# A change to a kernel

A Trainium2 kernel in raw Bass. Each change is traced through the code before it is run; then its result is given, and at the end why.

## The inputs

From the reference program:

~~~python
kernel_name = 'mk_decoder_postln_d2_seqx_r8_b56c59'
~~~

The reference program's inputs, by name, type and shape:

~~~text
x: float32 [16, 64, 128]
ctx_1024: float32 [16, 64, 128]
mask_Bx1x1xS2_ik0: int32 [16, 1, 1, 64]
L0_attn_wq: float32 [128, 128]
L0_attn_bq: float32 [128]
L0_attn_wk: float32 [128, 128]
L0_attn_bk: float32 [128]
L0_attn_wv: float32 [128, 128]
L0_attn_bv: float32 [128]
L0_attn_wp: float32 [128, 128]
L0_attn_bp: float32 [128]
L0_xattn_Wq: float32 [128, 128]
L0_xattn_bq: float32 [128]
L0_xattn_Wk: float32 [128, 128]
L0_xattn_bk: float32 [128]
L0_xattn_Wv: float32 [128, 128]
L0_xattn_bv: float32 [128]
L0_xattn_Wo: float32 [128, 128]
L0_xattn_bo: float32 [128]
L0_ffn_gate_w: float32 [8, 128]
L0_ffn_wg: float32 [8, 512, 128]
L0_ffn_wu: float32 [8, 512, 128]
L0_ffn_wd: float32 [8, 128, 512]
L1_attn_W_qkv: float32 [128, 3072]
L1_attn_W_out: float32 [1024, 128]
L1_xattn_Wq: float32 [128, 128]
L1_xattn_Wk: float32 [128, 128]
L1_xattn_Wv: float32 [128, 128]
L1_xattn_Wo: float32 [128, 128]
L1_ffn_W_fc: float32 [512, 128]
L1_ffn_ln_w: float32 [512]
L1_ffn_ln_b: float32 [512]
L1_ffn_W_proj: float32 [128, 512]
~~~

## The kernel

This version passes the check below. Parts that the changes do not touch are left out, as marked.

~~~python
from contextlib import ExitStack
import numpy as np
import concourse.bass as bass
from concourse import mybir
F32 = mybir.dt.float32
BF16 = mybir.dt.bfloat16
I32 = mybir.dt.int32
U32 = mybir.dt.uint32
ALU = mybir.AluOpType
ACT = mybir.ActivationFunctionType
AX = mybir.AxisListType
P = 128
BATCH, SEQ = 16, 64
NT = BATCH * SEQ // P
HEADS = 16
DH = 8
DW = 64
PAIRS = HEADS // 2
EXPERTS, INNER = 8, 512
# ... lines 20 to 25 left out
BLOCKS = (2 * BATCH * SEQ + 8 * (P - 1)) // P
# ... lines 27 to 29 left out
def bf16_parts(value):
    parts, rest = [], np.float32(value)
    for _ in range(3):
        bits = np.array(rest, np.float32).view(np.uint32)
        part = np.array(bits & np.uint32(0xFFFF0000), np.uint32).view(np.float32)
# ... lines 35 to 49 left out
    for col, fill in ((C_FILL0, -1e9), (C_FILL1, -1e12)):
        for j, part in enumerate(bf16_parts(fill * np.sqrt(DH))):
# ... lines 52 to 62 left out
def decoder_kernel(nc, A, out):
    with ExitStack() as ctx:
        def sb(name, shape, dt=F32):
            return ctx.enter_context(nc.sbuf_tensor(name, shape, dt))
        def sem(name):
            return ctx.enter_context(nc.semaphore(name))
        running = {}
        class Mark:
            def __init__(self, name, total=0):
                if name not in running:
                    running[name] = [sem(name), 0]
                self.sem, self.base = running[name]
                running[name][1] += total
            def at(self, n):
                return self.sem, self.base + n
# ... lines 78 to 82 left out
        PS = ctx.enter_context(nc.psum_tensor("banks", [P, 8, BANK], F32))
        B_S, B_PT, B_Y, B_OX, B_K, B_Q = 0, 2, 4, 5, 6, 7
        cst = sb("cst", [P, C_END])
        X = sb("X", [P, NT, P])
        XR = sb("XR", [P, NT, P])
        XT = sb("XT", [P, NT * P])
# ... lines 89 to 91 left out
        PT = sb("PT", [P, 2, PAIRS, P])
# ... lines 93 to 139 left out
        before = sb("before", [P, NT + 1, EXPERTS], BF16)
# ... lines 141 to 153 left out
        routed = nc.dram_tensor("routed_rows", (ROWS, P), F32, kind="Internal").ap()
        ident = cst[:, C_ID:C_ID + P]
        def region(start, size, pattern=None, **k):
            v = U[:, start:start + size]
            return v.rearrange(pattern, **k) if pattern else v
        RAWW = region(0, 1536, "p (w f) -> p w f", w=12)
        CTXR = region(1536, 1024, "p (t f) -> p t f", t=NT)
        mki = region(2560, 1024).bitcast(I32).rearrange("p (t k) -> p t k", t=NT)
        mri = U[0:6, 3584:4096].bitcast(I32).rearrange("p (t k) -> p t k", t=NT)
        RAW = region(4096, 6144, "p (n w i) -> p n w i", n=4, w=3)
        SG = PR[:, 0, :].rearrange("p (k t) -> p k t", k=2)
        HF = PR[:, 1, :].rearrange("p (k t) -> p k t", k=2)
        HT = PT[:, 1].rearrange("p r q -> p (r q)").rearrange("p (n c t) -> p n c t", n=2, c=CH)
        LB = PT[:, 0, 0:4]
# ... lines 168 to 174 stand in the diff
        FH = region(0, 1024, "p (n i) -> p n i", n=2)
        FN = region(1024, 1024, "p (n i) -> p n i", n=2)
        FT = region(2048, 1024, "p (n c t) -> p n c t", n=2, c=CH)
        s_id = sem("identity_loaded")
        s_cst = sem("cst_loaded")
# ... lines 180 to 185 left out
        s_raw = [sem("expert_weights_loaded_%d" % n) for n in range(4)]
# ... lines 187 to 195 left out
        s_z = sem("blocks_zeroed")
        s_tern = sem("ternary_weights_made")
        s_out = sem("output_stored")
        s_rt = sem("routing_constants_made")
        s_zt = sem("zero_tile_made")
# ... lines 201 to 206 stand in the diff
                  "L0_xattn_Wq", "L0_xattn_Wk", "L0_xattn_Wv", "L0_xattn_Wo",
                  "L1_xattn_Wq", "L1_xattn_Wk", "L1_xattn_Wv", "L1_xattn_Wo"]
        block = ctx.enter_context(nc.Block())
        class Transposes:
            def __init__(self, name, groups, banks):
                self.groups, self.banks = groups, banks
                self.mm, self.copied = sem(name + "_transposed"), [sem(name + "_copied_act"), sem(name + "_copied_dve")]
            def pe(self, pe, some=None):
                for g in some or range(len(self.groups)):
# ... lines 216 to 221 left out
                    bank = self.banks[g % len(self.banks)]
                    for n, (src, k) in enumerate(blocks):
                        m = pe.transpose(PS[:, bank, n * P:n * P + k], src, ident[0:k, 0:k])
                    m.then_inc(self.mm, 1)
            def copies(self, eng, part, some=None):
                for g in some or range(len(self.groups)):
                    if g % 2 != part:
                        continue
                    _, blocks, dst = self.groups[g]
                    eng.wait_ge(self.mm, g + 1)
                    src = PS[:, self.banks[g % len(self.banks)], 0:sum(k for _, k in blocks)]
                    if part == 0:
                        eng.activation(dst, src, ACT.Copy).then_inc(self.copied[0], 1)
                    else:
                        eng.tensor_copy(dst, src).then_inc(self.copied[1], 1)
            def done(self, eng, n=None):
                n = len(self.groups) if n is None else n
                eng.wait_ge(self.copied[0], (n + 1) // 2)
                if n > 1:
                    eng.wait_ge(self.copied[1], n // 2)
        def x_group(g):
            return ([(s_id, 16), (s_x[g], 16)], [(X[:, 4 * g + j, :], P) for j in range(4)], XT[:, BANK * g:BANK * (g + 1)])
# ... lines 244 to 253 left out
        class Norm:
            def __init__(self, name):
# ... lines 256 to 260 left out
                self.ln = Mark("normed", NT)
# ... lines 262 to 272 left out
            def apply(self, dve, i, src):
                dve.wait_ge(*self.rstd.at(i + 1))
                dve.tensor_scalar(X[:, i, :], src, mv[:, i % 2, 0:1], rstd[:, i % 2, :],
                                  ALU.subtract, ALU.mult).then_inc(self.ln.sem, 1)
                dve.wait_ge(*self.ln.at(i + 1))
        class Stage:
# ... lines 279 to 297 stand in the diff
                pe.transpose(PS[:, B_OX, 2 * P:3 * P], X[:, i, :], ident).then_inc(self.norm.xmm.sem, 1)
            def x_act(self, act, job):
                i = job.i
                act.wait_ge(*self.norm.xmm.at(i + 1))
                act.activation(XT[:, i * P:(i + 1) * P], PS[:, B_OX, 2 * P:3 * P], ACT.Copy).then_inc(self.norm.xev.sem, 1)
            def r_dve(self, dve, job):
                i = job.i
                dve.wait_ge(*self.o_mm.at(i + 1))
                res = X
                if self.row is not None:
                    res = XR
                    dve.wait_ge(*self.res.at(i + 1))
                dve.tensor_tensor(R[:, i % 2, :], PS[:, B_OX, P:2 * P], res[:, i, :], ALU.add).then_inc(self.norm.r.sem, 1)
# ... lines 311 to 316 left out
            def max_dve(self, dve, job):
                i, n = job.i, job.n
                dve.wait_ge(*self.s_mm.at(i + 1))
                s = PS[:, B_S:B_S + 2, :].rearrange("q g (h k) -> q (g h) k", k=SEQ)
                dve.tensor_reduce(mx[:, n % 2, :], s, AX.X, ALU.max).then_inc(self.max.sem, 1)
                dve.wait_ge(*self.max.at(i + 1))
                if job.ago(2):
                    dve.wait_ge(*job.ago(2).p_used())
                if self.wide:
                    o = PR[:, n % 2, :].rearrange("q (u a k) -> q a u k", a=2, k=SEQ)
                    dve.tensor_tensor(o, s.rearrange("q (a u) k -> q a u k", a=2),
                                      bc(mx[:, n % 2, :].rearrange("q (a u) -> q a u", a=2), 3, SEQ),
                                      ALU.subtract).then_inc(self.sub.sem, 1)
                else:
                    dve.tensor_tensor(PR[:, n % 2, :].rearrange("q (h k) -> q h k", k=SEQ), s,
                                      bc(mx[:, n % 2, :], 2, SEQ), ALU.subtract).then_inc(self.sub.sem, 1)
            def exp_act(self, act, job):
                act.wait_ge(*self.sub.at(job.i + 1))
                p = PR[:, job.n % 2, :]
                act.activation(p, p, ACT.Exp, scale=self.scale).then_inc(self.exp.sem, 1)
            def t_pe(self, pe, job):
                i, n = job.i, job.n
                pe.wait_ge(*(self.share if self.wide else self.exp).at(i + 1))
                for m in range(2):
                    if job.before:
                        pe.wait_ge(*job.before.pt_read(m))
# ... lines 343 to 345 left out
            def pt_act(self, act, job):
                i, n = job.i, job.n
                if job.ago(2):
                    act.wait_ge(*job.ago(2).pt_used())
                for m in range(2):
                    act.wait_ge(*self.t_mm.at(2 * i + m + 1))
                    act.activation(PT[:, n % 2, 4 * m:4 * m + 4, :].rearrange("p r q -> p (r q)"),
                                   PS[:, B_PT + m, :], ACT.Copy).then_inc(self.pt.sem, 1)
            def p_used(self, i):
                return self.t_mm.at(2 * i + 2)
            def pt_read(self, i, m):
                return self.pt.at(2 * i + m + 1)
            def s_read(self, i):
                return self.sub.at(i + 1)
        class Narrow(Stage):
            def __init__(self, name, w, src, rope=False, bias=None, fill=None, row=None, next_row=None):
                self.w, self.src, self.rope, self.bias, self.fill = w, src, rope, bias, fill
# ... lines 363 to 369 left out
                self.max, self.sub, self.exp = Mark("row_max_made", NT), Mark("max_subtracted", NT), Mark("exponentials_made", NT)
                self.t_mm, self.pt, self.pv = Mark("p_transposed", 2 * NT), Mark("pT_copied", 2 * NT), Mark("v_weighed", NT)
                self.rec, self.yn, self.y_mm = Mark("reciprocals_made", NT), Mark("y_normalized", NT), Mark("y_transposed", NT)
                self.yt, self.o_mm = Mark("yT_copied", NT), Mark("y_projected", NT)
                self.norm = Norm(name)
                self.norm.xr = Mark("bias_added", NT if next_row is not None else 0)
# ... lines 376 to 379 left out
            def qk_read(self, i):
                return [(self.tmpk if self.rope else self.k_ready).at(i + 1), (self.tmpq if self.rope else self.q_ready).at(i + 1)]
            def qk_pe(self, pe, job):
                i = job.i
                if self.input is not None:
                    pe.wait_ge(*self.input.xev.at(i + 1))
# ... lines 386 to 394 stand in the diff
            def v_pe(self, pe, job):
                i = job.i
                if job.ago(3):
                    pe.wait_ge(*job.ago(3).y_read())
                if job.before and not job.before.stage.wide:
                    for s in job.before.v_read():
                        pe.wait_ge(*s)
                for b in range(2):
                    for a in range(2):
                        m = pe.matmul(PS[64 * a:64 * a + 64, B_Y, 384 + 64 * b:448 + 64 * b],
                                      self.src[:, SEQ * (2 * i + b):SEQ * (2 * i + b + 1)],
                                      WT[:, self.w + 2, :].rearrange("f (r a d) -> f a r d", a=2, d=DH)[:, a],
                                      start=True, stop=True)
                m.then_inc(self.v_mm.sem, 1)
            def s_pe(self, pe, job):
                i, n = job.i, job.n
# ... lines 411 to 416 stand in the diff
                    for g in range(2):
                        f = slice(64 * g, 64 * g + 64)
                        pe.matmul(PS[q, B_S + g, :], QS[f, n % 3, q], KB[f, n % 2, b].rearrange("p h k -> p (h k)"),
                                  start=True, stop=False)
                for g in range(2):
                    o = PS[:, B_S + g, :].rearrange("q (h k) -> q h k", h=8)
                    if self.fill is None:
                        m = pe.matmul(o, idb[:, :], bc(caus[:, :], 1, 8), start=False, stop=True)
                    else:
                        m = pe.matmul(o, fills[:, self.fill, :], bc(mrb[:, i, :], 1, 8), start=False, stop=True)
                m.then_inc(self.s_mm.sem, 1)
            def va_pe(self, pe, job):
                i, n = job.i, job.n
                pe.wait_ge(*self.pt.at(2 * i + 2))
                pe.wait_ge(*self.v_ready.at(i + 1))
                if job.after2:
                    for s in job.after2.v_read():
                        pe.wait_ge(*s)
                if job.before:
                    pe.wait_ge(*job.before.y_read())
                w = 2 * (DH + 1)
                for r in range(PAIRS):
                    for b in range(2):
                        m = pe.matmul(PS[64 * b:64 * b + 64, B_Y, w * r:w * (r + 1)], PT[:, n % 2, r, 64 * b:64 * b + 64],
                                      VB[:, n % 3, r, b].rearrange("p a e -> p (a e)"), start=True, stop=True)
                m.then_inc(self.pv.sem, 1)
            def v_read(self, i):
                return [self.v_ready.at(i + 1)]
            def y_pe(self, pe, job):
                i, n = job.i, job.n
                pe.wait_ge(*self.yn.at(i + 1))
                if job.ago(2):
# ... lines 449 to 456 stand in the diff
                pe.matmul(PS[:, B_OX, P:2 * P], yT[:, job.n % 2, :], WT[:, self.w + 3, :],
                          start=True, stop=True).then_inc(self.o_mm.sem, 1)
            def qk_act(self, act, job):
                i, n, ab = job.i, job.n, self.bias
                if ab == 1 and i == 0:
                    act.wait_ge(s_b[1], 16 * NB)
                if self.rope:
                    for qk, bank, s, d in ((1, B_K, self.k_mm, self.tmpk), (0, B_Q, self.q_mm, self.tmpq)):
# ... lines 465 to 468 left out
                        act.activation(TMP[:, n % 2, 2 * (1 - qk):2 * (1 - qk) + 2, :].rearrange("p b k -> p (b k)"),
                                       PS[:, bank, 0:P], ACT.Identity, bias=qkb[:, ab, qk:qk + 1]).then_inc(d.sem, 1)
                    return
                act.wait_ge(*self.q_mm.at(i + 1))
                if job.ago(3):
                    act.wait_ge(*job.ago(3).stage.s_mm.at(job.ago(3).i + 1))
                if ab is None:
# ... lines 476 to 479 left out
            def v_act(self, act, job):
                i, n = job.i, job.n
                act.wait_ge(*self.v_mm.at(i + 1))
                act.wait_ge(s_z, 5)
                if job.ago(3):
                    act.wait_ge(*job.ago(3).pt_used())
                for a in range(2):
                    rows = slice(64 * a, 64 * a + 64)
                    m = act.activation(VB[rows, n % 3, :, :, a, 0:DH].rearrange("p r b d -> p b r d"),
                                       PS[rows, B_Y, 384:512].rearrange("p (b r d) -> p b r d", b=2, d=DH), ACT.Copy)
                m.then_inc(self.v_ready.sem, 1)
            def y_act(self, act, job):
                i, n = job.i, job.n
                act.wait_ge(*self.y_mm.at(i + 1))
                if i >= 2:
                    act.wait_ge(*self.o_mm.at(i - 1))
# ... lines 496 to 500 left out
            def qk_dve(self, dve, job):
# ... lines 502 to 524 left out
                if job.ago(2):
                    dve.wait_ge(*job.ago(2).kt_used())
# ... lines 527 to 529 left out
                else:
                    m = dve.scalar_tensor_tensor(kt, PS[:, B_K, 0:P], qkb[:, ab, 1:2], mk[:, i, :], ALU.add, ALU.mult)
# ... lines 532 to 534 left out
            def y_dve(self, dve, job):
                i, n = job.i, job.n
                dve.wait_ge(*self.pv.at(i + 1))
                y = PS[:, B_Y, 0:(DH + 1) * HEADS].rearrange("q (h e) -> q h e", e=DH + 1)
# ... lines 539 to 544 left out
            def blocks_pool(self, pool, job):
                i, n = job.i, job.n
                pool.wait_ge(*self.k_ready.at(i + 1))
                if job.ago(2):
                    pool.wait_ge(*job.ago(2).kb_used())
                for b in range(2):
                    pool.tensor_tensor(KB[:, n % 2, b], bc(KT[:, n % 2, b, :], 1, 8),
                                       bc(cst[:, C_HEAD:C_HEAD + 8], 2, SEQ), ALU.mult).then_inc(self.kb.sem, 1)
            def kb_used(self, i):
                return self.s_mm.at(i + 1)
            def cos_pool(self, pool, job):
                if self.rope:
# ... lines 557 to 560 left out
                    pool.tensor_tensor(TC[:, n % 2], TMP[:, n % 2], bc(cst[:, C_COS:C_COS + SEQ], 1, 4), ALU.mult)\
                        .then_inc(self.cosd.sem, 1)
                    pool.tensor_tensor(XR[:, i, :], X[:, i, :], rowb[:, 0, :], ALU.add).then_inc(self.res.sem, 1)
            def bias_pool(self, pool, job):
                if self.next_row is not None:
                    i = job.i
                    if i == 0 and self.next_row == 2:
                        pool.wait_ge(*fc.bias.at(1))
                    elif i == 0:
# ... lines 570 to 576 stand in the diff
                self.scale, self.row = float(DW) ** -0.5, None
                self.f_mm, self.f_act, self.f_dve = Mark("wide_projected"), Mark("wide_copied_act"), Mark("wide_copied_dve")
                self.s_mm = Mark("scored", NT)
                self.max, self.sub, self.exp = Mark("row_max_made", NT), Mark("max_subtracted", NT), Mark("exponentials_made", NT)
# ... lines 581 to 616 stand in the diff
                return B_K + f % 2
            def weights_pe(self, pe):
                for g in range(2):
                    for k in range(4):
                        m = pe.transpose(PS[:, g, P * k:P * (k + 1)], WQKV[:, 2, P * (4 * g + k):P * (4 * g + k + 1)], ident)
                    m.then_inc(self.wv_mm.sem, 1)
            def products_pe(self, pe):
# ... lines 624 to 626 left out
                for g in range(2):
                    for k in range(4):
                        for a in range(2):
                            rows, u = slice(64 * a, 64 * a + 64), 4 * g + k
                            m = pe.matmul(PS[:, 2 - 2 * g + a, P * k:P * (k + 1)], WVT[rows, u, :], WOUT[rows, u, :],
                                          start=True, stop=True)
                    m.then_inc(self.vo_mm.sem, 1)
            def weights_copy(self, eng, part):
                eng.wait_ge(*self.wv_mm.at(part + 1))
                self.copy(eng, part, WVT[:, 4 * part:4 * part + 4, :].rearrange("p u f -> p (u f)"), PS[:, part, :])\
                    .then_inc(self.wv_cp[part].sem, 1)
            def products_copy(self, eng, part):
                for g in range(2):
                    eng.wait_ge(*self.vo_mm.at(g + 1))
                    self.copy(eng, part, WVO[:, part, 4 * g:4 * g + 4, :].rearrange("p u f -> p (u f)"), PS[:, 2 - 2 * g + part, :])\
                        .then_inc(self.vo_cp[part].sem, 1)
            def qkw_pe(self, pe, job):
# ... lines 644 to 647 left out
                        pe.wait_ge(*c.at(2))
                for f in range(4):
                    bank = self.fill(pe, self.qk_fill(i) + f)
                    for k in range(4):
                        u = 4 * (f % 2) + k
# ... lines 653 to 676 stand in the diff
                        for b in range(2):
                            m = pe.matmul(PS[64 * b:64 * b + 64, B_S + a, SEQ * u:SEQ * (u + 1)],
# ... lines 679 to 698 stand in the diff
                i, n = job.i, job.n
                if i >= 2:
                    eng.wait_ge(*self.s_mm.at(i - 1))
                for k in range(4):
                    f = self.qk_fill(i) + k
# ... lines 704 to 719 stand in the diff
                pool.wait_ge(*self.rec.at(i + 1))
                p = PR[:, n % 2, :].rearrange("q (h k) -> q h k", k=SEQ)
                pool.tensor_tensor(p, p, bc(rs[:, n % 2, :], 2, SEQ), ALU.mult).then_inc(self.share.sem, 1)
            def sum_dve(self, dve, job):
                i, n = job.i, job.n
                dve.wait_ge(*self.exp.at(i + 1))
                s = PR[:, n % 2, :].rearrange("q (h k) -> q h k", k=SEQ)
                dve.tensor_reduce(mx[:, n % 2, :], s, AX.X, ALU.add).then_inc(self.sum.sem, 1)
# ... lines 728 to 731 left out
        class Ternary(Stage):
            def __init__(self, name):
# ... lines 734 to 741 left out
                self.t_mm, self.ht, self.o_mm = Mark("hidden_transposed"), Mark("hiddenT_copied"), Mark("ternary_projected")
                self.norm = Norm(name)
            def s_read(self, i):
                return self.gelu.at(i + 1)
            def magnitudes(self, dve):
                dve.wait_ge(s_fc, 64)
                for n in range(2):
                    dve.tensor_reduce(gam[:, n:n + 1], FCW[:, n].rearrange("p c f -> p (c f)"), AX.X, ALU.add,
# ... lines 750 to 786 left out
            def s_pe(self, pe, job):
# ... lines 788 to 791 left out
                if i < 2:
                    pe.wait_ge(*job.ago(i + 1).s_read())
# ... lines 794 to 799 left out
            def pt_act(self, act, job):
# ... lines 801 to 803 left out
            def exp_act(self, act, job):
# ... lines 805 to 808 left out
                act.activation(FH[:, i % 2, :], PS[:, B_S + i % 2, :], ACT.Gelu).then_inc(self.gelu.sem, 1)
# ... lines 810 to 829 left out
            def va_pe(self, pe, job):
                i = job.i
                pe.wait_ge(*self.n.at(i + 1))
                if i >= 2:
                    pe.wait_ge(*self.ht.at(i - 1))
                else:
                    pe.wait_ge(*job.ago(i + 1).pt_read(i))
                for c in range(CH):
                    m = pe.transpose(PS[:, B_PT + i % 2, P * c:P * (c + 1)], FN[:, i % 2, P * c:P * (c + 1)], ident)
                m.then_inc(self.t_mm.sem, 1)
            def ya_act(self, act, job):
                i = job.i
                act.wait_ge(*self.t_mm.at(i + 1))
                if i >= 2:
                    act.wait_ge(*self.o_mm.at(i - 1))
                act.activation(FT[:, i % 2].rearrange("p c t -> p (c t)"), PS[:, B_PT + i % 2, :], ACT.Copy).then_inc(self.ht.sem, 1)
            def o_pe(self, pe, job):
                i = job.i
                pe.wait_ge(*self.ht.at(i + 1))
                if job.before:
                    pe.wait_ge(*job.before.r_read())
                if job.ago(2) and job.ago(2).stage is not self:
                    pe.wait_ge(*job.ago(2).x_read())
                for c in range(CH):
                    m = pe.matmul(PS[:, B_OX, P:2 * P], FT[:, i % 2, c, :], FCT[:, 1, c, :], start=(c == 0), stop=(c == CH - 1))
                m.then_inc(self.o_mm.sem, 1)
            def x_pe(self, pe, job):
                pass
            def x_act(self, act, job):
                pass
        class Tile:
            def __init__(self, stage, i, n, stream):
                self.stage, self.i, self.n, self.stream = stage, i, n, stream
            def ago(self, k):
                return self.stream[self.n - k] if self.n >= k else None
            @property
            def before(self):
                return self.ago(1)
            @property
            def after(self):
                return self.stream[self.n + 1] if self.n + 1 < len(self.stream) else None
            @property
            def after2_any(self):
                return self.stream[self.n + 2] if self.n + 2 < len(self.stream) else None
            @property
            def after2(self):
                t = self.after2_any
                return t if t and not isinstance(t.stage, Ternary) and not t.stage.wide else None
# ... lines 878 to 883 left out
            def s_read(self):
                return self.stage.s_read(self.i)
            def y_read(self):
                return self.stage.y_read(self.i)
            def v_read(self):
                return self.stage.v_read(self.i)
# ... lines 890 to 893 left out
            def x_read(self):
                return self.stage.norm.xev.at(self.i + 1)
            def r_read(self):
                return self.stage.norm.r.at(self.i + 1)
        def stream_of(*stages):
            tiles = []
            for st in stages:
                for i in range(NT):
                    tiles.append(Tile(st, i, len(tiles), tiles))
            return tiles
        DEPTH = 6
# ... lines 905 to 912 stand in the diff
            for j in range(len(tiles) + DEPTH):
                a = at(tiles, j - 2)
                if a:
                    a.stage.s_pe(pe, a)
                y = at(tiles, j - 5)
                if y:
                    y.stage.y_pe(pe, y)
                b = at(tiles, j - 1)
                if b:
                    b.stage.qkw_pe(pe, b)
                b = at(tiles, j)
                after_v = a and a.stage.wide
                if b and not after_v:
                    b.stage.qk_pe(pe, b)
                if a:
                    a.stage.v_pe(pe, a)
                extra(pe, j, False)
                t, v = at(tiles, j - 3), at(tiles, j - 4)
                if v and v.stage.wide:
                    v.stage.va_pe(pe, v)
                if t:
                    t.stage.t_pe(pe, t)
                if v:
                    v.stage.ty_pe(pe, v)
                first_v = v and not v.stage.wide and y and y.stage.wide
                if first_v:
                    v.stage.va_pe(pe, v)
                if y:
                    y.stage.o_pe(pe, y)
                if v and not first_v and not v.stage.wide:
                    v.stage.va_pe(pe, v)
# ... lines 944 to 947 left out
                x = turned(tiles, j)
# ... lines 949 to 951 left out
        def stream_act(act, tiles, extra):
            for j in range(len(tiles) + DEPTH):
                y = at(tiles, j - 5)
                if y:
                    y.stage.y_act(act, y)
                b, q, v = at(tiles, j), at(tiles, j - 1), at(tiles, j - 2)
                if q:
                    q.stage.qkw_copies(act, 0, q)
                after_v = v and v.stage.wide
# ... lines 961 to 973 stand in the diff
                if w:
                    w.stage.ya_act(act, w)
                if v and not hidden:
                    v.stage.exp_act(act, v)
                if b and after_v:
                    b.stage.qk_act(act, b)
                x = turned(tiles, j)
                if x:
                    x.stage.x_act(act, x)
                extra(act, j, True)
        def stream_dve(dve, tiles, extra):
            for j in range(len(tiles) + DEPTH):
                y = at(tiles, j - 5)
                if y:
                    y.stage.y_dve(dve, y)
                t, x = at(tiles, j - 3), turned(tiles, j)
# ... lines 990 to 994 left out
                if t and not hidden:
                    t.stage.sum_dve(dve, t)
                v = at(tiles, j - 2)
                if v:
                    v.stage.max_dve(dve, v)
# ... lines 1000 to 1007 stand in the diff
                    w.stage.ya_dve(dve, w)
                r = summed(tiles, j)
                if r:
                    r.stage.r_dve(dve, r)
                if hidden:
# ... lines 1013 to 1016 left out
        def stream_pool(pool, tiles, extra):
            for j in range(len(tiles) + DEPTH):
                t = at(tiles, j - 3)
                if t:
                    t.stage.shares_pool(pool, t)
                b = at(tiles, j - 1)
                if b:
                    b.stage.blocks_pool(pool, b)
                b = at(tiles, j)
# ... lines 1026 to 1029 left out
                r = summed(tiles, j)
                if r:
                    r.stage.rsqrt_pool(pool, r)
                x = turned(tiles, j)
# ... lines 1034 to 1038 left out
        class Routed:
# ... lines 1040 to 1057 left out
            def weights_pe(self, pe, g):
                e, w = g // 3, g % 3
                if w == 0:
                    pe.wait_ge(s_raw[e % 4], 48 * (e // 4 + 1))
# ... lines 1062 to 1065 left out
                else:
                    pe.wait_ge(*pre[-1].s_read())
# ... lines 1068 to 1089 left out
            def choose(self, dve, k):
# ... lines 1091 to 1105 left out
                for t in range(lo, hi):
# ... lines 1107 to 1110 left out
                    dve.tensor_tensor(before[:, t + 1, :], before[:, t, :], chosen[:, t, :], ALU.add).then_inc(self.bef.sem, 1)
            def rank_bank(self, k):
                return B_K if k == len(GROUPS) - 1 else B_Q
            def rank_pe(self, pe, k):
# ... lines 1115 to 1120 left out
                bank = self.rank_bank(k)
# ... lines 1122 to 1129 left out
            def place(self, dve, k):
# ... lines 1131 to 1138 left out
                dve.tensor_reduce(posf[:, lo:hi, :], pm[:, 0:n], AX.X, ALU.add).then_inc(self.posf.sem, 1)
# ... lines 1140 to 1149 left out
            def map_dve(self, dve):
# ... lines 1151 to 1161 left out
                dve.tensor_reduce(count, full, AX.X, ALU.add).then_inc(mark.sem, 1)
# ... lines 1163 to 1166 left out
                dve.tensor_reduce(end, upto, AX.X, ALU.add).then_inc(mark.sem, 1)
# ... lines 1168 to 1170 left out
                dve.tensor_reduce(which, past[:, :, 0:7], AX.X, ALU.add).then_inc(mark.sem, 1)
# ... lines 1172 to 1175 left out
                dve.tensor_reduce(skip, past, AX.X, ALU.add).then_inc(mark.sem, 1)
# ... lines 1177 to 1187 left out
            def rows_sp(self, sp):
                sp.wait_ge(*self.map.at(12))
# ... lines 1190 to 1192 left out
                sp.wait_ge(s_sc, 16 * 2 * NT)
                def load(j):
                    if j >= 4:
                        sp.wait_ge(*self.xt_mm.at(j - 3))
                    sp.dma_start(XG[:, j % 4, :], routed[bass.ds(at[j], P), :]).then_inc(s_xg[j % 4], 16)
                for j in range(4):
                    load(j)
                for j in range(BLOCKS):
                    if j + 4 < BLOCKS:
                        load(j + 4)
                    sp.wait_ge(*self.ycp.at(j + 1))
                    sp.dma_start(routed[bass.ds(at[j], P), :], YS[:, j % 3, :]).then_inc(s_ys[j % 3], 16)
            def block_pe(self, pe, j):
                pe.wait_ge(s_xg[j % 4], 16 * (j // 4 + 1))
# ... lines 1207 to 1259 left out
            def pe(self, pe):
# ... lines 1261 to 1288 left out
                pe.wait_ge(*self.silu.at(BLOCKS))
                wide.weights_pe(pe)
                pe.wait_ge(*self.xgt.at(BLOCKS))
                fct.pe(pe, [0])
                pe.wait_ge(*self.ycp.at(BLOCKS))
                fct.pe(pe, [1])
                pe.wait_ge(*self.mul.at(BLOCKS))
# ... lines 1296 to 1345 left out
            def pool(self, pool):
                self.scatter(pool, len(GROUPS) - 1)
                pool.wait_ge(s_xg[0], 16)
# ... lines 1349 to 1351 left out
                for k in range(3):
                    pool.wait_ge(s_ys[k], 16 * len(range(k, BLOCKS, 3)))
# ... lines 1354 to 1387 left out
            def apply(self, dve, t):
                norm = self.norm
                dve.wait_ge(*norm.rstd.at(t + 1))
                dve.tensor_scalar(X[:, t, :], R[:, t % 2, :], mv8[:, t, 0:1], rstd8[:, t, :],
                                  ALU.subtract, ALU.mult).then_inc(norm.ln.sem, 1)
            def x_pe(self, pe, t):
                norm = self.norm
                pe.wait_ge(*norm.ln.at(t + 1))
                if t >= 1:
                    pe.wait_ge(*norm.xev.at(t))
                pe.transpose(PS[:, B_OX, 2 * P:3 * P], X[:, t, :], ident).then_inc(norm.xmm.sem, 1)
            def x_act(self, act, t):
                norm = self.norm
                act.wait_ge(*norm.xmm.at(t + 1))
                act.activation(XT[:, t * P:(t + 1) * P], PS[:, B_OX, 2 * P:3 * P], ACT.Copy).then_inc(norm.xev.sem, 1)
# ... lines 1403 to 1406 left out
        moe = Routed(a1.norm)
        wide = Wide("wide")
        wide.input = moe.norm
# ... lines 1410 to 1471 left out
        def post_pe(pe, j, late):
            for t in TURNED.get((j, late), ()):
                moe.x_pe(pe, t)
            if j == 4 and not late:
                pe.wait_ge(*moe.norm.xev.at(NT))
# ... lines 1477 to 1487 left out
        def load_biases(eng, b):
            w, o = (("L0_attn_b", "p"), ("L0_xattn_b", "o"))[b]
            for n, x in enumerate("qk"):
                eng.dma_start(qkb[:, b, n:n + 1], A[w + x].rearrange("(p o) -> p o", o=1)).then_inc(s_b[b], 16)
            eng.dma_start(bvc[:, b:b + 1], A[w + "v"].rearrange("(p o) -> p o", o=1)).then_inc(s_b[b], 16)
            eng.dma_start(rowb[:, b, :], A[w + o].partition_broadcast(P)).then_inc(s_b[b], 16)
        @block.sync
        def _(sp):
            def load(dst, src, s, **k):
                sp.dma_start(dst, src, **k).then_inc(s, 16)
            x = A["x"].rearrange("(t b) s f -> (b s) t f", b=2)
            load(X[:, 0:4, :], x[:, 0:4], s_x[0])
            for n in range(4):
                load(RAWW[:, n, :], A[WNAMES[n]], s_w0)
            load_biases(sp, 0)
            load(X[:, 4:8, :], x[:, 4:8], s_x[1])
# ... lines 1504 to 1507 left out
            load_biases(sp, 1)
            mask = A["mask_Bx1x1xS2_ik0"].rearrange("(t b) x y k -> b (x y) t k", b=2)
            load(mki.rearrange("p t (b k) -> p t b k", b=2),
                 A["mask_Bx1x1xS2_ik0"].rearrange("(t b) x y k -> (x y) t b k", b=2).to_broadcast([P, NT, 2, SEQ]), s_m)
            for j in range(3):
                load(mri[2 * j:2 * j + 2, :, :], mask[:, 0], s_m)
            def load_expert(e):
                for w, name in enumerate(("L0_ffn_wg", "L0_ffn_wu")):
                    load(RAW[:, e % 4, w].rearrange("p (c h) -> p c h", c=CH),
                         A[name][e].rearrange("(c i) h -> i c h", c=CH), s_raw[e % 4])
                load(RAW[:, e % 4, 2], A["L0_ffn_wd"][e], s_raw[e % 4])
# ... lines 1519 to 1525 left out
            sp.wait_ge(s_zt, 1)
            load(routed.rearrange("(p r) f -> p r f", p=P), bc(zero[:, :], 1, ROWS // P), s_zr)
            weights.done(sp)
            later.done(sp)
            sp.wait_ge(s_mk0, 2)
            sp.wait_ge(s_mk, 1)
            load(U[:, 0:3 * HEADS * DW], A["L1_attn_W_qkv"], s_wide)
            for e in range(4, EXPERTS):
# ... lines 1534 to 1539 stand in the diff
                sp.dma_start(out_v[:, i, :], X[:, i, :]).then_inc(s_out, 16)
            sp.wait_ge(s_out, 16 * NT)
        @block.gpsimd
        def _(pool):
            pool.memset(half[:, :], -0.5).then_inc(s_half, 1)
            pool.memset(zero[:, :], 0.0).then_inc(s_zt, 1)
# ... lines 1546 to 1548 left out
            for b in range(2):
                for a in range(2):
                    pool.tensor_copy(VB[:, :, :, b, a, DH], bc(cst[:, C_HALF + a:C_HALF + a + 1], 1, 3).to_broadcast([P, 3, PAIRS]))\
# ... lines 1552 to 1557 left out
            moe.pool(pool)
            stream_pool(pool, post, no_pool)
        @block.scalar
        def _(act):
# ... lines 1562 to 1566 left out
            moe.act(act)
# ... lines 1568 to 1570 left out
        def _(dve):
# ... lines 1572 to 1574 left out
            dve.tensor_copy(caus[:, :], cst[:, C_CAUSAL:C_CAUSAL + SEQ]).then_inc(s_bf, 1)
# ... lines 1576 to 1581 left out
            dve.memset(before[:, 0, :], 0.0).then_inc(s_rt, 1)
# ... lines 1583 to 1606 left out
~~~

## The check

Each version is built for the chip and then run in the instruction-level simulator with its race detector on. The run must end, and the outputs must be finite and agree with the reference within bounds. A version can fail by a data race, a semaphore race, a deadlock, NaN or inf, wrong values, a read of memory that it has not written, or a refusal by the build. The simulator fills memory that was never written with NaN and refuses most reads of bytes that still belong to an earlier tile.

## Change 1, to the kernel above

~~~diff
--- before.py
+++ after.py
@@ -168,7 +168,8 @@
         FA = PT[:, 0].rearrange("p (n c) q -> p n (c q)", n=2)
         WRAW = region(0, 3072, "p (m c) -> p c m", c=3)
         QK = region(0, 4096, "p (n c u t) -> p n c u t", n=2, c=2, u=PAIRS)
-        VW = region(4096, 6144, "p (n b u f) -> p n b u f", n=3, b=2, u=PAIRS)
+        XS = region(4096, 1024, "p (t f) -> p t f", t=NT)
+        PX = region(5120, 4096, "p (n a u b q) -> p n a u b q", n=2, a=2, u=PAIRS, b=2)
         WFREE = WALL[:, 0:3, :, :].rearrange("p e w i -> p (e w i)")
         WVT = WFREE[:, 0:1024].rearrange("p (u f) -> p u f", u=PAIRS)
         WVO = WFREE[:, 1024:3072].rearrange("p (a u f) -> p a u f", a=2, u=PAIRS)
@@ -201,6 +202,7 @@
         s_zr = sem("routed_rows_zeroed")
         s_sc = sem("tokens_scattered")
         s_xg = [sem("routed_tokens_loaded_%d" % k) for k in range(4)]
+        s_xs = sem("halves_exchanged")
         s_ys = [sem("expert_outputs_stored_%d" % k) for k in range(3)]
         s_yg = [sem("expert_outputs_gathered_%d" % t) for t in range(NT)]
         WNAMES = ["L0_attn_wq", "L0_attn_wk", "L0_attn_wv", "L0_attn_wp",
@@ -279,19 +281,18 @@
             def none(self, eng, job):
                 pass
             qk_pe = qkw_pe = v_pe = s_pe = t_pe = va_pe = ty_pe = vb_pe = y_pe = o_pe = x_pe = none
-            qk_act = v_act = pt_act = y_act = exp_act = x_act = ya_act = none
+            qk_act = v_act = pt_act = y_act = exp_act = x_act = ya_act = first_weighed_act = none
             y_dve = ya_dve = sum_dve = max_dve = qk_dve = none
             blocks_pool = cos_pool = hidden_pool = bias_pool = shares_pool = none
             wide = False
             def qkw_copies(self, eng, part, job):
                 pass
-            vw_copies = qkw_copies
             def x_pe(self, pe, job):
                 i = job.i
                 pe.wait_ge(*self.norm.ln.at(i + 1))
                 if i + 1 < NT:
                     pe.wait_ge(*self.norm.r.at(i + 2))
-                elif job.after is not None and not self.wide:
+                elif job.after is not None:
                     pe.wait_ge(*job.after.stage.norm.r.at(1))
                 if i >= 1:
                     pe.wait_ge(*self.norm.xev.at(i))
@@ -386,9 +387,6 @@
                 if job.before:
                     for s in job.before.stage.qk_read(job.before.i):
                         pe.wait_ge(*s)
-                if job.ago(2) and job.ago(2).stage.wide:
-                    for s in job.ago(2).v_read():
-                        pe.wait_ge(*s)
                 for bank, w, src, s in ((B_K, 1, self.src, self.k_mm), (B_Q, 0, XT, self.q_mm)):
                     pe.matmul(PS[:, bank, 0:P], WT[:, self.w + w, :], src[:, P * i:P * (i + 1)],
                               start=True, stop=True).then_inc(s.sem, 1)
@@ -411,6 +409,9 @@
                 pe.wait_ge(*self.q_ready.at(i + 1))
                 if job.before:
                     pe.wait_ge(*job.before.s_read())
+                if job.ago(3) and job.ago(3).stage.wide:
+                    for s in job.ago(3).stage.px_read(job.ago(3).i, 1):
+                        pe.wait_ge(*s)
                 for b in range(2):
                     pe.wait_ge(*self.kb.at(2 * i + b + 1))
                     q = slice(64 * b, 64 * b + 64)
@@ -449,8 +450,6 @@
                     pe.wait_ge(*job.ago(2).x_read())
                 if job.before:
                     pe.wait_ge(*job.before.r_read())
-                    if job.before.stage.wide:
-                        pe.wait_ge(*job.before.x_read())
                 pe.transpose(PS[:, B_OX, 0:P], ysb[:, n % 2, :], ident).then_inc(self.y_mm.sem, 1)
             def o_pe(self, pe, job):
                 pe.wait_ge(*self.yt.at(job.i + 1))
@@ -570,7 +569,7 @@
                         pool.wait_ge(s_b[1], 16 * NB)
                     pool.wait_ge(*self.norm.ln.at(i + 1))
                     pool.tensor_tensor(XR[:, i, :], X[:, i, :], rowb[:, self.next_row, :], ALU.add).then_inc(self.norm.xr.sem, 1)
-        DVE_FILLS = [0, 0, 0, 1, 0, 1, 0, 1]
+        DVE_FILLS = [0, 0, 0, 1]
         class Wide(Stage):
             wide = True
             def __init__(self, name):
@@ -581,36 +580,30 @@
                 self.sum, self.rec = Mark("wide_summed", NT), Mark("reciprocals_made", NT)
                 self.share = Mark("shares_made", NT)
                 self.t_mm, self.pt = Mark("p_transposed", 2 * NT), Mark("pT_copied", 2 * NT)
+                self.px_mm = Mark("x_weighed", 2 * NT)
+                self.px_cp = [Mark("weighed_x_copied_act", 2 * NT), Mark("weighed_x_copied_dve", 2 * NT)]
                 self.o_mm = Mark("y_projected", NT)
                 self.wv_mm, self.wv_cp = Mark("wide_v_weights_transposed"), [Mark("wide_v_weights_copied_act"), Mark("wide_v_weights_copied_dve")]
                 self.vo_mm, self.vo_cp = Mark("wide_v_weights_projected"), [Mark("wide_products_copied_act"), Mark("wide_products_copied_dve")]
                 self.norm = Norm(name)
             def pt_used(self, i):
-                return self.o_mm.at(i + 1)
+                return self.px_mm.at(2 * i + 2)
             def y_read(self, i):
-                return self.norm.r.at(i + 1)
+                return self.sub.at(i + 1)
             def kt_used(self, i):
                 return self.s_mm.at(i + 1)
             kb_used = kt_used
-            def v_read(self, i):
-                return self.fills_read(self.v_fill(i) + 3)
+            def px_read(self, i, b):
+                return [c.at(2 * i + b + 1) for c in self.px_cp]
             def by(self, f):
-                return DVE_FILLS[self.kind(f)]
-            def kind(self, f):
-                if f < 4:
-                    return f
-                if f < 8 * NT - 4:
-                    return (f - 4) % 8
-                return 4 + f % 4
+                return DVE_FILLS[f % 4]
             def fills_read(self, f):
                 d = sum(self.by(k) for k in range(f + 1))
                 return [self.f_act.at(f + 1 - d), self.f_dve.at(d)]
             def qk_read(self, i):
                 return self.fills_read(self.qk_fill(i) + 3)
             def qk_fill(self, i):
-                return 8 * i - 4 if i else 0
-            def v_fill(self, i):
-                return 8 * i + 8 if i < NT - 1 else 8 * NT - 4
+                return 4 * i
             def fill(self, pe, f):
                 if f >= 2:
                     pe.wait_ge(*self.fills_read(f - 2)[self.by(f - 2)])
@@ -653,24 +646,63 @@
                         m = pe.matmul(PS[:, bank, P * k:P * (k + 1)], WQKV[:, f // 2, P * u:P * (u + 1)],
                                       XT[:, P * i:P * (i + 1)], start=True, stop=True)
                     m.then_inc(self.f_mm.sem, 1)
-            def v_pe(self, pe, job):
-                i = job.i
-                for f in range(4):
-                    b, g = f // 2, f % 2
-                    bank = self.fill(pe, self.v_fill(i) + f)
-                    if f == 0 and job.after and not job.after.stage.wide:
-                        for s in job.after.stage.qk_read(job.after.i):
-                            pe.wait_ge(*s)
+            def weigh_pe(self, pe, job, b):
+                i, n = job.i, job.n
+                if b == 0:
+                    pe.wait_ge(*self.pt.at(2 * i + 2))
+                    pe.wait_ge(s_xs, 32 * (i + 1))
+                    pe.wait_ge(*job.after2_any.s_read())
+                else:
+                    for s in self.px_read(i, 0):
+                        pe.wait_ge(*s)
+                for a in range(2):
+                    rows = slice(64 * a, 64 * a + 64)
+                    m = pe.matmul(PS[:, B_S + a, :], (X if a == b else XS)[rows, i, :],
+                                  PT[rows, n % 2, :, 64 * b:64 * b + 64], start=True, stop=True)
+                m.then_inc(self.px_mm.sem, 1)
+            def va_pe(self, pe, job):
+                self.weigh_pe(pe, job, 0)
+            def ty_pe(self, pe, job):
+                self.weigh_pe(pe, job, 1)
+            def weighed_copy(self, eng, part, job, b):
+                i, n = job.i, job.n
+                if i >= 2 and b == 0:
+                    eng.wait_ge(*self.o_mm.at(i - 1))
+                eng.wait_ge(*self.px_mm.at(2 * i + b + 1))
+                self.copy(eng, part, PX[:, n % 2, part, :, b, :], PS[:, B_S + part, :].rearrange("p (u q) -> p u q", u=PAIRS))\
+                    .then_inc(self.px_cp[part].sem, 1)
+            def v_act(self, act, job):
+                pass
+            def first_weighed_act(self, act, job):
+                self.weighed_copy(act, 0, job, 0)
+            def ya_act(self, act, job):
+                self.weighed_copy(act, 0, job, 1)
+            def ya_dve(self, dve, job):
+                for b in range(2):
+                    self.weighed_copy(dve, 1, job, b)
+            def o_pe(self, pe, job):
+                i, n = job.i, job.n
+                for s in self.px_read(i, 1):
+                    pe.wait_ge(*s)
+                if job.before:
+                    pe.wait_ge(*job.before.r_read())
+                if job.ago(2):
+                    pe.wait_ge(*job.ago(2).x_read())
+                for u in range(PAIRS):
                     for a in range(2):
-                        m = pe.matmul(PS[64 * a:64 * a + 64, bank, :], XT[:, SEQ * (2 * i + b):SEQ * (2 * i + b + 1)],
-                                      WVO[:, a, 4 * g:4 * g + 4, :].rearrange("p u f -> p (u f)"), start=True, stop=True)
-                    m.then_inc(self.f_mm.sem, 1)
+                        h = 2 * u + a
+                        m = pe.matmul(PS[:, B_OX, P:2 * P], PX[:, n % 2, a, u].rearrange("p b q -> p (b q)"), WVO[:, a, u, :],
+                                      start=(h == 0), stop=(h == HEADS - 1))
+                m.then_inc(self.o_mm.sem, 1)
             def s_pe(self, pe, job):
                 i, n = job.i, job.n
                 for s in self.fills_read(self.qk_fill(i) + 3):
                     pe.wait_ge(*s)
                 if job.before:
                     pe.wait_ge(*job.before.s_read())
+                if job.ago(3):
+                    for s in self.px_read(i - 3, 1):
+                        pe.wait_ge(*s)
                 for u in range(PAIRS):
                     for a in range(2):
                         rows = slice(64 * a, 64 * a + 64)
@@ -679,20 +711,6 @@
                                           QK[rows, n % 2, 0, u, 64 * b:64 * b + 64], QK[rows, n % 2, 1, u, 64 * b:64 * b + 64],
                                           start=True, stop=True)
                 m.then_inc(self.s_mm.sem, 1)
-            def va_pe(self, pe, job):
-                i, n = job.i, job.n
-                pe.wait_ge(*self.pt.at(2 * i + 2))
-                for s in self.v_read(i):
-                    pe.wait_ge(*s)
-                if job.before:
-                    pe.wait_ge(*job.before.r_read())
-                if job.ago(2):
-                    pe.wait_ge(*job.ago(2).x_read())
-                for u in range(PAIRS):
-                    for b in range(2):
-                        m = pe.matmul(PS[64 * b:64 * b + 64, B_OX, P:2 * P], PT[:, n % 2, u, 64 * b:64 * b + 64], VW[:, n % 3, b, u, :],
-                                      start=(u == 0), stop=(u == PAIRS - 1))
-                m.then_inc(self.o_mm.sem, 1)
             def copy(self, eng, part, o, s):
                 return eng.activation(o, s, ACT.Copy) if part == 0 else eng.tensor_copy(o, s)
             def qkw_copies(self, eng, part, job):
@@ -704,16 +722,6 @@
                     if self.by(f) == part:
                         eng.wait_ge(*self.f_mm.at(f + 1))
                         self.copy(eng, part, QK[:, n % 2, k // 2, 4 * (k % 2):4 * (k % 2) + 4, :].rearrange("p u t -> p (u t)"),
-                                  PS[:, B_K + k % 2, :]).then_inc((self.f_act, self.f_dve)[part].sem, 1)
-            def vw_copies(self, eng, part, job):
-                i, n = job.i, job.n
-                if i >= 3:
-                    eng.wait_ge(*self.o_mm.at(i - 2))
-                for k in range(4):
-                    f = self.v_fill(i) + k
-                    if self.by(f) == part:
-                        eng.wait_ge(*self.f_mm.at(f + 1))
-                        self.copy(eng, part, VW[:, n % 3, k // 2, 4 * (k % 2):4 * (k % 2) + 4, :].rearrange("p u f -> p (u f)"),
                                   PS[:, B_K + k % 2, :]).then_inc((self.f_act, self.f_dve)[part].sem, 1)
             def shares_pool(self, pool, job):
                 i, n = job.i, job.n
@@ -905,8 +913,7 @@
         def at(tiles, j):
             return tiles[j] if 0 <= j < len(tiles) else None
         def summed(tiles, j):
-            t, w = at(tiles, j - 5), at(tiles, j - 4)
-            return w if w and w.stage.wide else t if t and not t.stage.wide else None
+            return at(tiles, j - 5)
         def turned(tiles, j):
             return summed(tiles, j - 1)
         def stream_pe(pe, tiles, extra):
@@ -961,13 +968,13 @@
                 if b and not after_v:
                     b.stage.qk_act(act, b)
                 if v:
-                    v.stage.vw_copies(act, 0, v)
                     v.stage.v_act(act, v)
                 extra(act, j, False)
-                t = at(tiles, j - 3)
+                t, w = at(tiles, j - 3), at(tiles, j - 4)
+                if w:
+                    w.stage.first_weighed_act(act, w)
                 if t:
                     t.stage.pt_act(act, t)
-                w = at(tiles, j - 4)
                 hidden = v and isinstance(v.stage, Ternary)
                 if hidden:
                     v.stage.exp_act(act, v)
@@ -1000,8 +1007,6 @@
                 b, q = at(tiles, j), at(tiles, j - 1)
                 if q:
                     q.stage.qkw_copies(dve, 1, q)
-                if v:
-                    v.stage.vw_copies(dve, 1, v)
                 extra(dve, j, False)
                 w = at(tiles, j - 4)
                 if w:
@@ -1534,6 +1539,10 @@
                 sp.wait_ge(*moe.w_mm.at(3 * (e - 3)))
                 load_expert(e)
             moe.rows_sp(sp)
+            for t in range(NT):
+                sp.wait_ge(*moe.norm.ln.at(t + 1))
+                for a in range(2):
+                    sp.dma_start(XS[64 * a:64 * a + 64, t, :], X[64 - 64 * a:128 - 64 * a, t, :]).then_inc(s_xs, 16)
             out_v = out.rearrange("(t b) s f -> (b s) t f", b=2)
             for i in range(NT):
                 sp.wait_ge(*fc.norm.ln.at(i + 1))
~~~

### Trace

1. Hunks in order.
- VW (U columns 4096..10239) is replaced by XS (4096..5119) and PX (5120..9215).
- A new semaphore `s_xs` is added.
- The Stage stubs gain `first_weighed_act` and lose `vw_copies`. `x_pe` now waits for the next stage's r for wide too.
- Narrow `qk_pe` drops the wait on wide v fills. Narrow `s_pe` gains a wait on `px_read` of ago(3). Narrow `y_pe` drops `before.x_read()`.
- DVE_FILLS shrinks to 4 entries, with `qk_fill = 4*i`.
- Wide gains `px_mm`, `px_cp`, `weigh_pe`, `weighed_copy` and `o_pe`, and loses `v_pe`, the old `va_pe` and `vw_copies`.
- `summed` becomes `at(tiles, j-5)`.
- ACT and DVE call orders change.
- SP issues 16 SBUF to SBUF DMAs from X into XS, all on `s_xs`.

2. Shapes. PX has 4096 = 2·2·8·2·64 columns, so q = 64. PX ends at 9216, inside the old 10240. `weigh_pe` has a [64,128] stationary operand, a [64, 8, 64] moving operand and a [128,512] fp32 output, which is exactly one bank. X and PT both start on partition 64a. `o_pe` takes PX[.., a, u] as [128,128] and WVO[:, a, u, :] as [128,128]. These are legal.

3. Algebra. PT rows 64a hold the keys of head a in pair u, with columns 64b for batch b. X rows 64a hold batch a. For a == b, X is right. Otherwise XS rows 64a come from `X[64 - 64 * a:128 - 64 * a]`, which is batch 1-a = b. The sum over 16 heads in B_OX has one start at h == 0 and one stop at h == 15. The values agree.

4. Fills. Tile i uses fills 4i..4i+3, with the last at 31. Kinds 0..2 go to ACT and kind 3 to DVE. For f = 3, d = 1 and the waits are f_act 3, f_dve 1. For f = 31, d = 8, giving f_act 24, f_dve 8. Bank B_K + f%2 in `fill` matches B_K + k%2 in the copy, since 4i is even. This closes.

5. Can the new PE order lock? At iteration j, PE runs s_pe(j-2), qkw_pe(j-1), va_pe(j-4), t_pe(j-3), ty_pe(j-4), o_pe(j-5), x_pe(j-6).
- va_pe needs `after2_any.s_read()`, the sub of tile j-2. DVE makes that in `max_dve` before `ya_dve`, and its p_used wait concerns t_mm of tile j-4, issued at j-1.
- ty_pe needs both b=0 copies. ACT runs `first_weighed_act` before `pt_act`, and DVE runs b=0 first in `ya_dve`.
- DVE's b=1 copy waits for ty_pe, whose predecessor t_pe needs shares of tile j-3. The exponentials are from j-1, and `sum_dve` comes earlier on DVE at j.
- No cycle shows.

6. What if the tile two ahead were Ternary? Its s_read is gelu, made by `exp_act` after `first_weighed_act` on ACT, so PE and ACT would block each other. The `post` construction is left out. The L1_xattn weights, and Narrow code that tests `job.ago(3).stage.wide`, show a Narrow stage following wide, whose s_read is sub on DVE. The suspicion does not stand on the printed lines.

7. Banks B_S and B_S+1. s_pe(j-2) waits for both px_cp of tile j-5 at b=1, made at j-1. The weighing of tile j-4 waits for sub(j-2), which follows the max read on DVE. b=1 waits for both b=0 copies. For Narrow tiles 8, 9 and 10, ago(3) is wide 5, 6 and 7, covered by the added wait. No bank is shared unordered.

8. B_OX. o_pe(j-5) waits for r(j-6) and xev(j-7). x_pe(j-6) waits for r(j-5), whose matmul precedes it on PE. For the wide to Narrow edge, x_pe of tile 7 waits for r of tile 8, and y_pe of tile 8 waits for r(7) and xev(6). The removed `before.x_read()` would have waited for a transpose issued later, so dropping it matches the new schedule.

9. PX and PT slots. The PX copy for i >= 2 waits for o_mm(i-1), the o_pe of tile i-2. PT slot reuse waits for px_mm 2i+2 of ago(2). X[:, i] is overwritten only after r(i), o_mm(i) and both weighings, and those follow the XS wait. These are ordered provided the XS wait means what it says.

10. Now the XS producer. SP runs, for t = 0..7, `sp.wait_ge(*moe.norm.ln.at(t + 1))`, then two `sp.dma_start(XS[...]).then_inc(s_xs, 16)`. No wait on `s_xs` stands between trips. So t=0's two DMAs may be in flight while t=1, 2 and later ones are issued, as soon as the vector engine posts those ln marks. All 16 transfers share one semaphore, with a final value of 256.

11. The consumer: `pe.wait_ge(s_xs, 32 * (i + 1))`. For i = 0 it asks for 32. The increments summing to 32 can be 16 from (0,0) and 16 from (1,0), or engine-level parts of several transfers, while (0,1) has not landed. For i = 3 it asks for 128 of up to 256, with the same ambiguity. Only i = 7 asks for 256, the full total. The Trainium skill's DMA page says completion is not FIFO per issuing engine and that DMAs in flight sharing one semaphore can satisfy an earlier threshold too early; it asks for one semaphore per in-flight slot.

12. Does another wait ensure that only t=0's transfers have been issued? PE reaches va_pe of tile 0 at j = 4, and `post_pe` even waits `moe.norm.xev.at(NT)` at j == 4, so all eight X tiles are normalized by then. Nothing ties SP's issue of t >= 1 to PE's consumption of tile 0. The overlap is the normal case.

13. Contrast with other loads. `s_xg[j % 4]`, `s_ys[j % 3]`, `s_x[g]` and `s_yg[t]` each have their own semaphore, while `s_sc`, `s_out` and `s_b` show waits on full totals. `s_xs` has neither protection. Partial thresholds are reachable by different sets of increments, on every schedule where several exchanges are outstanding.

14. Weighing. Algebra, banks and slots close. Schedule cycles close given the Narrow stage after wide. The remaining fault is the shared DMA semaphore, an ambiguous wait whose symptom underneath would be a read of XS half-landed. The expected first report is a semaphore race on `s_xs`; a data race on XS is the second possibility.

Verdict before the run: it fails with a semaphore race (chance of passing: 7 in 100).

### Result

The version failed with a semaphore race.

~~~text
SemaphoreRace: PE (I-6119) waits for semaphore $134 halves_exchanged >= 32, which can be met by SP (I-352) (incremented it to 16), SP (I-353) (incremented it to 32) and also by SP (I-373) (incremented it to 240), SP (I-374) (incremented it to 256): on hardware the wait may pass after either.
~~~

## Trying a fix

Steps 10 and 11 found this fault: PE's `>= 32` on `halves_exchanged` is tile 0's wait; I-352/I-353 are its pair, I-373/I-374 the last pair, reaching 256. Only a full total identifies all sixteen completions, and XS holds eight tiles, so waiting for it needs no semaphore added.

~~~diff
--- before.py
+++ after.py
@@ -651,5 +651,5 @@
                 if b == 0:
                     pe.wait_ge(*self.pt.at(2 * i + 2))
-                    pe.wait_ge(s_xs, 32 * (i + 1))
+                    pe.wait_ge(s_xs, 32 * NT)
                     pe.wait_ge(*job.after2_any.s_read())
                 else:
~~~

The wait for 256 needs all sixteen increments, so no subset can meet it. SP's exchanges wait only for moe's norms, which `post_pe` already awaits through `xev.at(NT)` before the first weighing, so no cycle should appear. The first wait also covers later tiles, and the overwriting of X stays behind it. The main risk is a hidden race: the exchanges start while left-out moe work may still use U's columns 4096 to 5119. Chance of passing: 79 in 100.

The patched version passed the check.

The run confirms that waiting for the full total removes the report; the patched version was not run on a chip. The patch cures the race but adds more order than needed: tile 0's weighing now waits for all eight tiles' exchanges, giving up their overlap with earlier weighings. "SP's exchanges wait only for moe's norms" is too narrow: SP runs `moe.rows_sp(sp)` first, with its own waits such as `sp.wait_ge(*self.ycp.at(j + 1))`.

## Why change 1 failed

The deciding rule is on the DMA page of the Trainium skill, as step 11 says. Before the change no exchange existed: the projected values, not yet weighed, reached VW through copies by ACT and DVE, each counted on its own engine's mark, and PE waited for `fills_read`.

A chip would be exposed too. The page reports stale reads on trn2 from this pattern. For this kernel it was not run, and how often PE would arrive early is unknown.

The trace in hindsight. The forecast was right, and steps 10 and 11 decided it.

Step 6 rested on the left-out construction of `post`, and it says so. The passing run supports that reading, and likewise the bank, slot and cycle findings of steps 5, 7, 8 and 9 in the simulator. The data race on XS named second in step 14 is the same missing guarantee, and the patched version does not have it, since every tile's weighing waits for the full total.

To carry over. When a change adds a loop of DMAs on one semaphore with consumers waiting at rising partial counts, check for each later DMA whether its increments are ordered after the earlier wait, or after the increments which that wait counts. If they are ordered after neither, the partial count is not safe: wait for a count that includes every DMA that may be in flight by then, here the full total, or give each DMA or group that is waited for separately its own semaphore.
